# DLRM tower: eight small embedding tables fetched by one-hot float32r matmuls through a shared PSUM ring, with single-buffered MLP stages

A Trainium2 kernel in raw Bass, reviewed for correctness before it was run.

## The reference

~~~python
import numpy as np
import jax
import jax.numpy as jnp
def _softmax(x, axis=-1):
    return jax.nn.softmax(x, axis=axis)
def _gelu(x):
    return jax.nn.gelu(x, approximate=True)
def _silu(x):
    return jax.nn.silu(x)
def _sigmoid(x):
    return jax.nn.sigmoid(x)
def _layernorm(x, axis=-1, eps=1e-05):
    m = jnp.mean(x, axis=axis, keepdims=True)
    v = jnp.var(x, axis=axis, keepdims=True)
    return (x - m) / jnp.sqrt(v + eps)
def _scatter_add(tgt, idx, src, axis=0):
    return tgt.at[idx].add(src)
def _segment_sum(src, seg, n):
    return jax.ops.segment_sum(src, seg, n)
kernel_name = 'mk_dlrm_tower_d1_rec_r8_315771'
def setup_inputs(seed: int=0):
    np.random.seed(seed)
    _w = jnp.asarray
    def _rec_inputs():
        import jax
        import jax.numpy as jnp
        _tk = jax.random.key(seed)
        ids = jnp.stack([jax.random.randint(jax.random.fold_in(_tk, 200 + f), (512,), 0, v, jnp.int32) for f, v in enumerate([12500, 1250, 125000, 12500, 12500, 1250, 1000, 1000, 12500, 1000, 12500, 1250, 12500, 1250, 1000, 12500, 1000, 1000, 1000, 1250, 1250, 12500, 1250, 1250, 1250, 1250])], axis=1)
        tbl_0 = 0.05 * jax.random.normal(jax.random.fold_in(_tk, 500 + 0), (12500, 128), jnp.float32)
        tbl_1 = 0.05 * jax.random.normal(jax.random.fold_in(_tk, 500 + 1), (1250, 128), jnp.float32)
        tbl_2 = 0.05 * jax.random.normal(jax.random.fold_in(_tk, 500 + 2), (125000, 128), jnp.float32)
        tbl_3 = 0.05 * jax.random.normal(jax.random.fold_in(_tk, 500 + 3), (12500, 128), jnp.float32)
        tbl_4 = 0.05 * jax.random.normal(jax.random.fold_in(_tk, 500 + 4), (12500, 128), jnp.float32)
        tbl_5 = 0.05 * jax.random.normal(jax.random.fold_in(_tk, 500 + 5), (1250, 128), jnp.float32)
        tbl_6 = 0.05 * jax.random.normal(jax.random.fold_in(_tk, 500 + 6), (1000, 128), jnp.float32)
        tbl_7 = 0.05 * jax.random.normal(jax.random.fold_in(_tk, 500 + 7), (1000, 128), jnp.float32)
        tbl_8 = 0.05 * jax.random.normal(jax.random.fold_in(_tk, 500 + 8), (12500, 128), jnp.float32)
        tbl_9 = 0.05 * jax.random.normal(jax.random.fold_in(_tk, 500 + 9), (1000, 128), jnp.float32)
        tbl_10 = 0.05 * jax.random.normal(jax.random.fold_in(_tk, 500 + 10), (12500, 128), jnp.float32)
        tbl_11 = 0.05 * jax.random.normal(jax.random.fold_in(_tk, 500 + 11), (1250, 128), jnp.float32)
        tbl_12 = 0.05 * jax.random.normal(jax.random.fold_in(_tk, 500 + 12), (12500, 128), jnp.float32)
        tbl_13 = 0.05 * jax.random.normal(jax.random.fold_in(_tk, 500 + 13), (1250, 128), jnp.float32)
        tbl_14 = 0.05 * jax.random.normal(jax.random.fold_in(_tk, 500 + 14), (1000, 128), jnp.float32)
        tbl_15 = 0.05 * jax.random.normal(jax.random.fold_in(_tk, 500 + 15), (12500, 128), jnp.float32)
        tbl_16 = 0.05 * jax.random.normal(jax.random.fold_in(_tk, 500 + 16), (1000, 128), jnp.float32)
        tbl_17 = 0.05 * jax.random.normal(jax.random.fold_in(_tk, 500 + 17), (1000, 128), jnp.float32)
        tbl_18 = 0.05 * jax.random.normal(jax.random.fold_in(_tk, 500 + 18), (1000, 128), jnp.float32)
        tbl_19 = 0.05 * jax.random.normal(jax.random.fold_in(_tk, 500 + 19), (1250, 128), jnp.float32)
        tbl_20 = 0.05 * jax.random.normal(jax.random.fold_in(_tk, 500 + 20), (1250, 128), jnp.float32)
        tbl_21 = 0.05 * jax.random.normal(jax.random.fold_in(_tk, 500 + 21), (12500, 128), jnp.float32)
        tbl_22 = 0.05 * jax.random.normal(jax.random.fold_in(_tk, 500 + 22), (1250, 128), jnp.float32)
        tbl_23 = 0.05 * jax.random.normal(jax.random.fold_in(_tk, 500 + 23), (1250, 128), jnp.float32)
        tbl_24 = 0.05 * jax.random.normal(jax.random.fold_in(_tk, 500 + 24), (1250, 128), jnp.float32)
        tbl_25 = 0.05 * jax.random.normal(jax.random.fold_in(_tk, 500 + 25), (1250, 128), jnp.float32)
        _rk = jax.random.fold_in(_tk, 7)
        r_dense_features = 7.22013e-05 + 1.00017 * jax.random.normal(jax.random.fold_in(_rk, 101), (512, 128), jnp.float32)
        W_top1 = 0.0456912 * jax.random.normal(jax.random.fold_in(_tk, 801), (479, 512), jnp.float32)
        W_top2 = 0.0441942 * jax.random.normal(jax.random.fold_in(_tk, 802), (512, 256), jnp.float32)
        W_top3 = 0.0625 * jax.random.normal(jax.random.fold_in(_tk, 803), (256, 1), jnp.float32)
        b_top1 = jnp.zeros((512,), jnp.float32)
        b_top2 = jnp.zeros((256,), jnp.float32)
        return (r_dense_features, ids, tbl_0, tbl_1, tbl_2, tbl_3, tbl_4, tbl_5, tbl_6, tbl_7, tbl_8, tbl_9, tbl_10, tbl_11, tbl_12, tbl_13, tbl_14, tbl_15, tbl_16, tbl_17, tbl_18, tbl_19, tbl_20, tbl_21, tbl_22, tbl_23, tbl_24, tbl_25, W_top1, b_top1, W_top2, b_top2, W_top3)
    r_dense_features, ids, tbl_0, tbl_1, tbl_2, tbl_3, tbl_4, tbl_5, tbl_6, tbl_7, tbl_8, tbl_9, tbl_10, tbl_11, tbl_12, tbl_13, tbl_14, tbl_15, tbl_16, tbl_17, tbl_18, tbl_19, tbl_20, tbl_21, tbl_22, tbl_23, tbl_24, tbl_25, W_top1, b_top1, W_top2, b_top2, W_top3 = _rec_inputs()
    def _L0_rec_setup():
        import jax, jax.numpy as jnp
        import numpy as np
        FEATURE_NUM = 27
        key = jax.random.key(seed)
        k1, k2 = jax.random.split(key)
        B, N, D = (8192, FEATURE_NUM - 1, 128)
        dense_features = jax.random.normal(k1, (B, D), dtype=jnp.float32)
        sparse_features = jax.random.normal(k2, (B, N, D), dtype=jnp.float32)
        return {'dense_features': dense_features, 'sparse_features': sparse_features}
    _L0_rec_all = _L0_rec_setup()
    _L0_rec_in = {k: v for k, v in _L0_rec_all.items() if k in ()}
    del _L0_rec_all
    return {'r_dense_features': r_dense_features, 'ids': ids, 'tbl_0': tbl_0, 'tbl_1': tbl_1, 'tbl_2': tbl_2, 'tbl_3': tbl_3, 'tbl_4': tbl_4, 'tbl_5': tbl_5, 'tbl_6': tbl_6, 'tbl_7': tbl_7, 'tbl_8': tbl_8, 'tbl_9': tbl_9, 'tbl_10': tbl_10, 'tbl_11': tbl_11, 'tbl_12': tbl_12, 'tbl_13': tbl_13, 'tbl_14': tbl_14, 'tbl_15': tbl_15, 'tbl_16': tbl_16, 'tbl_17': tbl_17, 'tbl_18': tbl_18, 'tbl_19': tbl_19, 'tbl_20': tbl_20, 'tbl_21': tbl_21, 'tbl_22': tbl_22, 'tbl_23': tbl_23, 'tbl_24': tbl_24, 'tbl_25': tbl_25, 'W_top1': W_top1, 'b_top1': b_top1, 'W_top2': W_top2, 'b_top2': b_top2, 'W_top3': W_top3}
def reference(r_dense_features, ids, tbl_0, tbl_1, tbl_2, tbl_3, tbl_4, tbl_5, tbl_6, tbl_7, tbl_8, tbl_9, tbl_10, tbl_11, tbl_12, tbl_13, tbl_14, tbl_15, tbl_16, tbl_17, tbl_18, tbl_19, tbl_20, tbl_21, tbl_22, tbl_23, tbl_24, tbl_25, W_top1, b_top1, W_top2, b_top2, W_top3):
    import jax
    import jax.numpy as jnp
    def _L0_rec_ref(dense_features, sparse_features):
        import jax, jax.numpy as jnp
        import numpy as np
        FEATURE_NUM = 27
        combined = jnp.concatenate([dense_features[:, None, :], sparse_features], axis=1)
        interactions = jnp.einsum('bfd,bgd->bfg', combined, combined)
        iu, ju = jnp.triu_indices(FEATURE_NUM, k=1)
        return interactions[:, iu, ju]
    e = jnp.stack([tbl_0[ids[:, 0]], tbl_1[ids[:, 1]], tbl_2[ids[:, 2]], tbl_3[ids[:, 3]], tbl_4[ids[:, 4]], tbl_5[ids[:, 5]], tbl_6[ids[:, 6]], tbl_7[ids[:, 7]], tbl_8[ids[:, 8]], tbl_9[ids[:, 9]], tbl_10[ids[:, 10]], tbl_11[ids[:, 11]], tbl_12[ids[:, 12]], tbl_13[ids[:, 13]], tbl_14[ids[:, 14]], tbl_15[ids[:, 15]], tbl_16[ids[:, 16]], tbl_17[ids[:, 17]], tbl_18[ids[:, 18]], tbl_19[ids[:, 19]], tbl_20[ids[:, 20]], tbl_21[ids[:, 21]], tbl_22[ids[:, 22]], tbl_23[ids[:, 23]], tbl_24[ids[:, 24]], tbl_25[ids[:, 25]]], axis=1)
    z = _L0_rec_ref(r_dense_features, e)
    z = z.reshape(z.shape[0], -1)
    h = jnp.concatenate([z, r_dense_features], axis=1)
    h = jnp.maximum(h @ W_top1 + b_top1, 0.0)
    h = jnp.maximum(h @ W_top2 + b_top2, 0.0)
    y = h @ W_top3
    return y
_drawn_inputs = setup_inputs
def setup_inputs(seed=0):
    import zlib
    import numpy as np
    out = dict(_drawn_inputs(seed))
    spreads = {'b_top1': (0.0, 0.1), 'b_top2': (0.0, 0.1)}
    factors = {}
    for name, (base, spread) in spreads.items():
        noise = np.random.default_rng([zlib.crc32(name.encode()), seed]).standard_normal(out[name].shape)
        drawn = base * np.exp(spread * noise) if base else spread * noise
        out[name] = jnp.asarray(drawn.astype(out[name].dtype))
    for name, factor in factors.items():
        out[name] = (out[name] * factor).astype(out[name].dtype)
    return out
~~~

## The kernel before

This version passed the check below.

~~~python
import concourse.bass as bass
from concourse import mybir
from contextlib import ExitStack
def dlrm_tower(nc, ids, dense, tables, w1_pairs, w1_dense, b1, w2, b2, w3, out):
    fp32 = mybir.dt.float32
    ALU = mybir.AluOpType
    ACT = mybir.ActivationFunctionType
    P = 128
    BATCH = out.shape[1]
    TILES = BATCH // P
    D = dense.shape[1]
    NT = len(tables)
    NF = NT + 1
    QUAD = 4
    NQ = -(-NF // QUAD)
    SHIFTS = NF // 2
    PITCH = NF + SHIFTS
    KI = 9
    KP = NF // KI
    H1, H2 = w1_dense.shape[1], w2.shape[1]
    M1, M2 = H1 // P, H2 // P
    BLK = 32
    QUADRANTS = P // BLK
    def quad_features(q):
        return range(QUAD * q, min(QUAD * q + QUAD, NF))
    def quad_samples_sem(q):
        return 16 * sum(1 for f in quad_features(q) if f > 0)
    ctx = ExitStack()
    with ctx:
        def sb(name, shape, dt=fp32):
            return ctx.enter_context(nc.sbuf_tensor(name, shape, dt))
        def ps(name, shape):
            return ctx.enter_context(nc.psum_tensor(name, shape, fp32))
        def sem(name):
            return ctx.enter_context(nc.semaphore(name))
        ids_sb = sb("ids_sb", [P, TILES, NT], mybir.dt.int32)
        emb = sb("emb", [P, TILES, NF, D])
        identity = sb("identity", [P, P])
        feat_t = sb("feat_t", [P, TILES, P * NF + BLK - NF])
        feat_v = feat_t[:, :, 0:P * NF].rearrange("p t (b f) -> p t b f", f=NF)
        pairs = sb("pairs", [P, BLK * PITCH])
        packed = sb("packed", [P, 2, NF * SHIFTS])
        pairs_t = sb("pairs_t", [KI * SHIFTS, TILES, KP, P])
        h1_t = sb("h1_t", [P, TILES, M1, P])
        h2_t = sb("h2_t", [P, TILES, M2, P])
        y_row = sb("y_row", [1, BATCH])
        w1p_sb = sb("w1p_sb", [KI * SHIFTS, KP, H1])
        w1d_sb = sb("w1d_sb", [P, H1])
        w2_sb = sb("w2_sb", [P, M1, H2])
        w3_sb = sb("w3_sb", [P, M2])
        b1_sb = sb("b1_sb", [P, M1])
        b2_sb = sb("b2_sb", [P, M2])
        tr_ps = [ps(f"tr_ps{i}", [P, QUAD, P]) for i in range(2)]
        gram_ps = ps("gram_ps", [P, BLK, BLK])
        h1_ps = [ps(f"h1_ps{i}", [P, QUAD, P]) for i in range(2)]
        y_bank = ps("y_bank", [P, QUAD, P])
        pairs_t_ps = ps("pairs_t_ps", [P, QUAD, P])
        h2_ps = [y_bank[:, 0, :], pairs_t_ps[:, QUAD - 1, :]]
        y_ps = y_bank[0:1, 1, :]
        ids_in = sem("ids_in")
        dense_in = sem("dense_in")
        weights_in = sem("weights_in")
        identity_zero = sem("identity_zero")
        identity_ready = sem("identity_ready")
        tail_zero = sem("tail_zero")
        gathered = [[sem(f"gathered_{t}_{q}") for q in range(NQ)] for t in range(TILES)]
        quad_transposed = sem("quad_transposed")
        quad_copied = [sem("quad_copied_dve"), sem("quad_copied_act")]
        gram_ready = sem("gram_ready")
        pairs_ready = sem("pairs_ready")
        packed_ready = sem("packed_ready")
        pairs_transposed = sem("pairs_transposed")
        pairs_t_ready = sem("pairs_t_ready")
        h1_summed = sem("h1_summed")
        h1_ready = [sem("h1_ready_dve"), sem("h1_ready_act")]
        h2_summed = sem("h2_summed")
        h2_ready = [sem("h2_ready_dve"), sem("h2_ready_act")]
        y_summed = sem("y_summed")
        y_ready = sem("y_ready")
        y_out = sem("y_out")
        block = ctx.enter_context(nc.Block())
        @block.sync
        def _(sp):
            sp.dma_start(ids_sb[:], ids).then_inc(ids_in, 16)
            sp.dma_start(emb[:, :, 0, :], dense.rearrange("(t p) d -> p t d", p=P)).then_inc(dense_in, 16)
            for dst, src in ((w1p_sb[:], w1_pairs), (w1d_sb[:], w1_dense),
                             (w2_sb[:], w2.rearrange("(k p) n -> p k n", p=P)),
                             (b1_sb[:], b1), (b2_sb[:], b2), (w3_sb[:], w3)):
                sp.dma_start(dst, src).then_inc(weights_in, 16)
            sp.wait_ge(y_ready, TILES)
            sp.dma_start(out, y_row[:]).then_inc(y_out, 16)
            sp.wait_ge(y_out, 16)
        @block.gpsimd
        def _(pool):
            nc.gpsimd.memset(feat_t[:, :, P * NF:], 0.0).then_inc(tail_zero, 1)
            nc.gpsimd.memset(identity[:], 0.0).then_inc(identity_zero, 1)
            pool.wait_ge(identity_zero, 1)
            nc.gpsimd.affine_select(out=identity[:], in_=identity[:], compare_op=ALU.not_equal, fill=1.0,
                                    base=0, pattern=[[-1, P]], channel_multiplier=1).then_inc(identity_ready, 1)
            pool.wait_ge(ids_in, 16)
            for t in range(TILES):
                for q in range(NQ):
                    for f in quad_features(q):
                        if f > 0:
                            pool.indirect_dma_start(
                                emb[:, t, f, :], None, tables[f - 1],
                                bass.IndirectOffsetOnAxis(ap=ids_sb[:, t, f - 1:f], axis=0),
                            ).then_inc(gathered[t][q], 16)
        def copy_quad(eng, copy, n):
            t, q = divmod(n, NQ)
            fs = quad_features(q)
            eng.wait_ge(quad_transposed, n + 1)
            copy(feat_v[:, t, :, fs[0]:fs[-1] + 1].rearrange("p b f -> p f b"),
                 tr_ps[n % 2][:, 0:len(fs), :]).then_inc(quad_copied[n % 2], 1)
        @block.vector
        def _(dve):
            def mlp_steps(t):
                dve.wait_ge(pairs_transposed, t + 1)
                nc.vector.tensor_copy(pairs_t[:, t, :, :], pairs_t_ps[0:KI * SHIFTS, 0:KP, :]).then_inc(
                    pairs_t_ready, 1)
                for m in range(0, M1, 2):
                    if t == 0 and m == 0:
                        dve.wait_ge(weights_in, 96)
                    dve.wait_ge(h1_summed, M1 * t + m + 1)
                    nc.vector.tensor_scalar(h1_t[:, t, m, :], h1_ps[m % 2][:, m // 2, :], b1_sb[:, m:m + 1], 0.0,
                                            ALU.add, ALU.max).then_inc(h1_ready[0], 1)
                dve.wait_ge(h2_summed, M2 * t + 1)
                nc.vector.tensor_scalar(h2_t[:, t, 0, :], h2_ps[0], b2_sb[:, 0:1], 0.0,
                                        ALU.add, ALU.max).then_inc(h2_ready[0], 1)
                dve.wait_ge(y_summed, t + 1)
                nc.vector.tensor_copy(y_row[:, t * P:(t + 1) * P], y_ps).then_inc(y_ready, 1)
            for t in range(TILES):
                for n in range(t * NQ, (t + 1) * NQ):
                    if n % 2 == 0:
                        copy_quad(dve, nc.vector.tensor_copy, n)
                dve.wait_ge(gram_ready, t + 1)
                if t >= 1:
                    dve.wait_ge(packed_ready, t)
                by_j = gram_ps[:].rearrange("p g j -> p j g")
                to_j = pairs[:].rearrange("p (i j) -> p j i", j=PITCH)
                nc.vector.transpose(to_j[:, 1:NF, :], by_j[:, 1:NF, :])
                nc.vector.transpose(to_j[:, NF:PITCH, :], by_j[:, 0:SHIFTS, :]).then_inc(pairs_ready, 1)
                dve.wait_ge(pairs_ready, t + 1)
                if t >= 2:
                    dve.wait_ge(pairs_transposed, t - 1)
                rows = pairs[:, 1:1 + NF * (PITCH + 1)].rearrange("p (i s) -> p i s", i=NF)
                nc.vector.tensor_copy(packed[:, t % 2, :].rearrange("p (i s) -> p i s", i=NF),
                                      rows[:, :, 0:SHIFTS]).then_inc(packed_ready, 1)
                mlp_steps(t)
        @block.scalar
        def _(act):
            act.wait_ge(weights_in, 96)
            for t in range(TILES):
                for n in range(t * NQ, (t + 1) * NQ):
                    if n % 2 == 1:
                        copy_quad(act, nc.scalar.copy, n)
                for m in range(1, M1, 2):
                    act.wait_ge(h1_summed, M1 * t + m + 1)
                    nc.scalar.activation(h1_t[:, t, m, :], h1_ps[m % 2][:, m // 2, :], ACT.Relu,
                                         bias=b1_sb[:, m:m + 1]).then_inc(h1_ready[1], 1)
                act.wait_ge(h2_summed, M2 * t + 2)
                nc.scalar.activation(h2_t[:, t, 1, :], h2_ps[1], ACT.Relu,
                                     bias=b2_sb[:, 1:2]).then_inc(h2_ready[1], 1)
        @block.tensor
        def _(pe):
            pe.wait_ge(identity_ready, 1)
            pe.wait_ge(dense_in, 16)
            pe.wait_ge(tail_zero, 1)
            for t in range(TILES):
                for n in range(t * NQ, (t + 1) * NQ):
                    q = n - t * NQ
                    pe.wait_ge(gathered[t][q], quad_samples_sem(q))
                    if n >= 2:
                        pe.wait_ge(quad_copied[n % 2], n // 2)
                    for k, f in enumerate(quad_features(q)):
                        last = nc.tensor.transpose(tr_ps[n % 2][:, k, :], emb[:, t, f, :], identity[:])
                    last.then_inc(quad_transposed, 1)
                n = (t + 1) * NQ
                pe.wait_ge(quad_copied[0], (n + 1) // 2)
                pe.wait_ge(quad_copied[1], n // 2)
                if t >= 1:
                    pe.wait_ge(pairs_ready, t)
                for g in range(BLK):
                    for c in range(QUADRANTS):
                        at = (BLK * c + g) * NF
                        last = nc.tensor.matmul(gram_ps[BLK * c:BLK * (c + 1), g, 0:NF],
                                                feat_t[:, t, at:at + BLK], feat_t[:, t, at:at + NF],
                                                start=True, stop=True)
                last.then_inc(gram_ready, 1)
                pe.wait_ge(packed_ready, t + 1)
                if t >= 1:
                    pe.wait_ge(h2_ready[1], t)
                for k in range(KP):
                    last = nc.tensor.transpose(pairs_t_ps[0:KI * SHIFTS, k, :],
                                               packed[:, t % 2, KI * SHIFTS * k:KI * SHIFTS * (k + 1)],
                                               identity[:])
                last.then_inc(pairs_transposed, 1)
                if t == 0:
                    pe.wait_ge(weights_in, 96)
                pe.wait_ge(pairs_t_ready, t + 1)
                for m in range(M1):
                    if t >= 1 or m >= 2:
                        pe.wait_ge(h1_ready[m % 2], (M1 // 2) * t + m // 2)
                    units = slice(m * P, (m + 1) * P)
                    nc.tensor.matmul(h1_ps[m % 2][:, m // 2, :], w1d_sb[:, units], feat_v[:, t, :, 0],
                                     start=True, stop=False)
                    for k in range(KP):
                        last = nc.tensor.matmul(h1_ps[m % 2][:, m // 2, :], w1p_sb[:, k, units], pairs_t[:, t, k, :],
                                                start=False, stop=(k == KP - 1))
                    last.then_inc(h1_summed, 1)
                for m in range(M2):
                    if t >= 1 and m == 0:
                        pe.wait_ge(y_ready, t)
                    for k in range(M1):
                        if m == 0:
                            pe.wait_ge(h1_ready[k % 2], (M1 // 2) * t + k // 2 + 1)
                        last = nc.tensor.matmul(h2_ps[m], w2_sb[:, k, m * P:(m + 1) * P], h1_t[:, t, k, :],
                                                start=(k == 0), stop=(k == M1 - 1))
                    last.then_inc(h2_summed, 1)
                for k in range(M2):
                    pe.wait_ge(h2_ready[k], t + 1)
                    last = nc.tensor.matmul(y_ps, w3_sb[:, k:k + 1], h2_t[:, t, k, :],
                                            start=(k == 0), stop=(k == M2 - 1))
                last.then_inc(y_summed, 1)
_TABLES = 26
_FEATURES = _TABLES + 1
def _pair_rows():
    import numpy as _np
    row = {}
    for a in range(_FEATURES):
        for b in range(a + 1, _FEATURES):
            row[a, b] = len(row)
    rows = [row[min(i, (i + s) % _FEATURES), max(i, (i + s) % _FEATURES)]
            for i in range(_FEATURES) for s in range(1, _FEATURES // 2 + 1)]
    return _np.array(rows)
def kernel(**inputs):
    import numpy as _np
    import concourse.bacc as _bacc
    from concourse import mybir as _mybir
    from concourse.bass_utils import run_bass_kernel_spmd as _run
    ids = _np.asarray(inputs["ids"])
    w1 = _np.asarray(inputs["W_top1"])
    batch = ids.shape[0]
    rows = _pair_rows()
    laid_out = {
        "ids": ids.reshape(batch // 128, 128, _TABLES).transpose(1, 0, 2),
        "dense": _np.asarray(inputs["r_dense_features"]),
        "w1_pairs": w1[rows].reshape(3, len(rows) // 3, -1).transpose(1, 0, 2),
        "w1_dense": w1[len(rows):],
        "b1": _np.asarray(inputs["b_top1"]).reshape(-1, 128).T,
        "w2": _np.asarray(inputs["W_top2"]),
        "b2": _np.asarray(inputs["b_top2"]).reshape(-1, 128).T,
        "w3": _np.asarray(inputs["W_top3"]).reshape(-1, 128).T,
    }
    for f in range(_TABLES):
        laid_out[f"tbl_{f}"] = _np.asarray(inputs[f"tbl_{f}"])
    nc = _bacc.Bacc("TRN2", target_bir_lowering=False, num_devices=1)
    arrays, aps = {}, {}
    for name, a in laid_out.items():
        a = _np.ascontiguousarray(a)
        arrays[f"in_{name}_dram"] = a
        aps[name] = nc.dram_tensor(f"in_{name}_dram", a.shape, _mybir.dt.from_np(a.dtype),
                                   kind="ExternalInput").ap()
    out = nc.dram_tensor("out_dram", (1, batch), _mybir.dt.float32, kind="ExternalOutput").ap()
    dlrm_tower(nc, aps["ids"], aps["dense"], [aps[f"tbl_{f}"] for f in range(_TABLES)],
               aps["w1_pairs"], aps["w1_dense"], aps["b1"], aps["w2"], aps["b2"], aps["w3"], out)
    r = _run(nc, [arrays], core_ids=[0])
    return r.results[0]["out_dram"].reshape(batch, 1)
~~~

## The change

The kernel cuts the number of indirect gathers by fetching eight small tables for batch tiles 1 to 3 on TensorE. Each table is loaded whole, split into a float32r high part and a float32r remainder, and multiplied by one-hot columns that VectorE builds from the ids. The result arrives already transposed in a three-bank PSUM ring, shared with the ordinary feature transposes and drained by ScalarE into `feat_t`. The selected tables move to the end of the feature order, and the rows of `W_top1` are permuted to match.

~~~diff
--- before.py
+++ after.py
@@ -1,9 +1,11 @@
 import concourse.bass as bass
 from concourse import mybir
 from contextlib import ExitStack
-def dlrm_tower(nc, ids, dense, tables, w1_pairs, w1_dense, b1, w2, b2, w3, out):
+def dlrm_tower(nc, ids, picked_ids, dense, tables, w1_pairs, w1_dense, b1, w2, b2, w3, out):
     fp32 = mybir.dt.float32
+    fp32r = mybir.dt.float32r
+    int32 = mybir.dt.int32
     ALU = mybir.AluOpType
     ACT = mybir.ActivationFunctionType
     P = 128
     BATCH = out.shape[1]
@@ -11,21 +13,38 @@
     D = dense.shape[1]
     NT = len(tables)
     NF = NT + 1
     QUAD = 4
-    NQ = -(-NF // QUAD)
+    NS = picked_ids.shape[0]
+    TS = TILES - picked_ids.shape[1] // P
+    picked_tables = tables[NT - NS:]
+    TROWS = 125
+    CHUNKS = [tbl.shape[0] // TROWS for tbl in picked_tables]
+    KMAX = max(CHUNKS)
+    SLOTS = 12
     SHIFTS = NF // 2
     PITCH = NF + SHIFTS
     KI = 9
     KP = NF // KI
     H1, H2 = w1_dense.shape[1], w2.shape[1]
     M1, M2 = H1 // P, H2 // P
     BLK = 32
     QUADRANTS = P // BLK
-    def quad_features(q):
-        return range(QUAD * q, min(QUAD * q + QUAD, NF))
-    def quad_samples_sem(q):
-        return 16 * sum(1 for f in quad_features(q) if f > 0)
+    def quads(t):
+        n = NF if t < TS else NF - NS
+        return [range(f, min(f + QUAD, n)) for f in range(0, n, QUAD)]
+    SELECT_AFTER = {(0, 1): [0], (0, 2): [1], (0, 3): [2], (0, 5): [3], (0, "gram"): [4],
+                    (1, 0): [5], (1, 1): [6], (1, 2): [7]}
+    SELECT_AFTER = {k: [s for s in v if s < NS] for k, v in SELECT_AFTER.items()}
+    RING = 3
+    turn = {}
+    for t in range(TILES):
+        for q in range(len(quads(t))):
+            turn["quad", t, q] = len(turn)
+            for s in SELECT_AFTER.get((t, q), []):
+                turn["select", s] = len(turn)
+        for s in SELECT_AFTER.get((t, "gram"), []):
+            turn["select", s] = len(turn)
     ctx = ExitStack()
     with ctx:
         def sb(name, shape, dt=fp32):
             return ctx.enter_context(nc.sbuf_tensor(name, shape, dt))
@@ -39,34 +58,50 @@
         feat_t = sb("feat_t", [P, TILES, P * NF + BLK - NF])
         feat_v = feat_t[:, :, 0:P * NF].rearrange("p t (b f) -> p t b f", f=NF)
         pairs = sb("pairs", [P, BLK * PITCH])
         packed = sb("packed", [P, 2, NF * SHIFTS])
-        pairs_t = sb("pairs_t", [KI * SHIFTS, TILES, KP, P])
-        h1_t = sb("h1_t", [P, TILES, M1, P])
-        h2_t = sb("h2_t", [P, TILES, M2, P])
+        pairs_t = sb("pairs_t", [KI * SHIFTS, KP, P])
+        h1_t = sb("h1_t", [P, M1, P])
+        h2_t = sb("h2_t", [P, M2, P])
+        ids_all = sb("ids_all", [P, 2, (TILES - TS) * P], int32)
+        row_int = [sb(f"row_int{k}", [TROWS, k], int32) for k in sorted(set(CHUNKS))]
+        row_of = {k: sb(f"row_of{k}", [TROWS, k]) for k in sorted(set(CHUNKS))}
+        table_raw = sb("table_raw", [TROWS, 2, KMAX * D])
+        table_hi = sb("table_hi", [TROWS, 2, KMAX * D], fp32r)
+        table_lo = sb("table_lo", [TROWS, 2, KMAX * D], fp32r)
+        one_hot = sb("one_hot", [TROWS, SLOTS, (TILES - TS) * P], fp32r)
         y_row = sb("y_row", [1, BATCH])
         w1p_sb = sb("w1p_sb", [KI * SHIFTS, KP, H1])
         w1d_sb = sb("w1d_sb", [P, H1])
         w2_sb = sb("w2_sb", [P, M1, H2])
         w3_sb = sb("w3_sb", [P, M2])
         b1_sb = sb("b1_sb", [P, M1])
         b2_sb = sb("b2_sb", [P, M2])
-        tr_ps = [ps(f"tr_ps{i}", [P, QUAD, P]) for i in range(2)]
+        ring = [ps(f"ring{i}", [P, QUAD, P]) for i in range(RING)]
         gram_ps = ps("gram_ps", [P, BLK, BLK])
-        h1_ps = [ps(f"h1_ps{i}", [P, QUAD, P]) for i in range(2)]
-        y_bank = ps("y_bank", [P, QUAD, P])
         pairs_t_ps = ps("pairs_t_ps", [P, QUAD, P])
-        h2_ps = [y_bank[:, 0, :], pairs_t_ps[:, QUAD - 1, :]]
-        y_ps = y_bank[0:1, 1, :]
+        mlp_ps = [ps(f"mlp_ps{i}", [P, QUAD, P]) for i in range(2)]
+        h1_ps = [mlp_ps[m % 2][:, m // 2, :] for m in range(M1)]
+        h2_ps = [mlp_ps[m][:, 2, :] for m in range(M2)]
+        y_ps = mlp_ps[0][0:1, 3, :]
         ids_in = sem("ids_in")
         dense_in = sem("dense_in")
         weights_in = sem("weights_in")
         identity_zero = sem("identity_zero")
         identity_ready = sem("identity_ready")
         tail_zero = sem("tail_zero")
-        gathered = [[sem(f"gathered_{t}_{q}") for q in range(NQ)] for t in range(TILES)]
-        quad_transposed = sem("quad_transposed")
-        quad_copied = [sem("quad_copied_dve"), sem("quad_copied_act")]
+        gathered = [[sem(f"gathered_{t}_{q}") for q in range(len(quads(t)))] for t in range(TILES)]
+        ring_filled = sem("ring_filled")
+        ring_copied = sem("ring_copied")
+        rows_numbered = sem("rows_numbered")
+        row_of_ready = sem("row_of_ready")
+        ids_all_in = [sem(f"ids_all_in{i}") for i in range(2)]
+        table_in = [sem(f"table_in{i}") for i in range(2)]
+        hi_ready = sem("hi_ready")
+        lo_ready = sem("lo_ready")
+        one_hot_ready = sem("one_hot_ready")
+        one_hot_used = sem("one_hot_used")
+        ids_all_used = sem("ids_all_used")
         gram_ready = sem("gram_ready")
         pairs_ready = sem("pairs_ready")
         packed_ready = sem("packed_ready")
         pairs_transposed = sem("pairs_transposed")
@@ -81,59 +116,83 @@
         block = ctx.enter_context(nc.Block())
         @block.sync
         def _(sp):
             sp.dma_start(ids_sb[:], ids).then_inc(ids_in, 16)
+            def load_table(s):
+                if s >= 2:
+                    sp.wait_ge(ids_all_used, s - 1)
+                sp.dma_start(ids_all[:, s % 2, :],
+                             picked_ids[s:s + 1, :].to_broadcast([P, picked_ids.shape[1]])).then_inc(
+                                 ids_all_in[s % 2], 16)
+                n = CHUNKS[s]
+                rows = picked_tables[s].rearrange("(p k) d -> p (k d)", k=n)
+                for a, b in ((0, 112), (112, TROWS)):
+                    sp.dma_start(table_raw[a:b, s % 2, 0:n * D], rows[a:b, :]).then_inc(table_in[s % 2], 16)
+            load_table(0)
             sp.dma_start(emb[:, :, 0, :], dense.rearrange("(t p) d -> p t d", p=P)).then_inc(dense_in, 16)
+            if NS > 1:
+                load_table(1)
             for dst, src in ((w1p_sb[:], w1_pairs), (w1d_sb[:], w1_dense),
                              (w2_sb[:], w2.rearrange("(k p) n -> p k n", p=P)),
                              (b1_sb[:], b1), (b2_sb[:], b2), (w3_sb[:], w3)):
                 sp.dma_start(dst, src).then_inc(weights_in, 16)
+            for s in range(2, NS):
+                load_table(s)
             sp.wait_ge(y_ready, TILES)
             sp.dma_start(out, y_row[:]).then_inc(y_out, 16)
             sp.wait_ge(y_out, 16)
         @block.gpsimd
         def _(pool):
             nc.gpsimd.memset(feat_t[:, :, P * NF:], 0.0).then_inc(tail_zero, 1)
             nc.gpsimd.memset(identity[:], 0.0).then_inc(identity_zero, 1)
+            for rows in row_int:
+                nc.gpsimd.iota(rows[:], pattern=[[1, rows.shape[1]]], base=0,
+                               channel_multiplier=rows.shape[1]).then_inc(rows_numbered, 1)
             pool.wait_ge(identity_zero, 1)
             nc.gpsimd.affine_select(out=identity[:], in_=identity[:], compare_op=ALU.not_equal, fill=1.0,
                                     base=0, pattern=[[-1, P]], channel_multiplier=1).then_inc(identity_ready, 1)
             pool.wait_ge(ids_in, 16)
             for t in range(TILES):
-                for q in range(NQ):
-                    for f in quad_features(q):
+                for q, features in enumerate(quads(t)):
+                    for f in features:
                         if f > 0:
                             pool.indirect_dma_start(
                                 emb[:, t, f, :], None, tables[f - 1],
                                 bass.IndirectOffsetOnAxis(ap=ids_sb[:, t, f - 1:f], axis=0),
                             ).then_inc(gathered[t][q], 16)
-        def copy_quad(eng, copy, n):
-            t, q = divmod(n, NQ)
-            fs = quad_features(q)
-            eng.wait_ge(quad_transposed, n + 1)
-            copy(feat_v[:, t, :, fs[0]:fs[-1] + 1].rearrange("p b f -> p f b"),
-                 tr_ps[n % 2][:, 0:len(fs), :]).then_inc(quad_copied[n % 2], 1)
         @block.vector
         def _(dve):
-            def mlp_steps(t):
-                dve.wait_ge(pairs_transposed, t + 1)
-                nc.vector.tensor_copy(pairs_t[:, t, :, :], pairs_t_ps[0:KI * SHIFTS, 0:KP, :]).then_inc(
-                    pairs_t_ready, 1)
-                for m in range(0, M1, 2):
-                    if t == 0 and m == 0:
-                        dve.wait_ge(weights_in, 96)
-                    dve.wait_ge(h1_summed, M1 * t + m + 1)
-                    nc.vector.tensor_scalar(h1_t[:, t, m, :], h1_ps[m % 2][:, m // 2, :], b1_sb[:, m:m + 1], 0.0,
-                                            ALU.add, ALU.max).then_inc(h1_ready[0], 1)
-                dve.wait_ge(h2_summed, M2 * t + 1)
-                nc.vector.tensor_scalar(h2_t[:, t, 0, :], h2_ps[0], b2_sb[:, 0:1], 0.0,
-                                        ALU.add, ALU.max).then_inc(h2_ready[0], 1)
-                dve.wait_ge(y_summed, t + 1)
-                nc.vector.tensor_copy(y_row[:, t * P:(t + 1) * P], y_ps).then_inc(y_ready, 1)
+            def make_one_hot(s):
+                n, before = CHUNKS[s], sum(CHUNKS[:s])
+                dve.wait_ge(ids_all_in[s % 2], 16 * (s // 2 + 1))
+                for k in range(n):
+                    if k == 2:
+                        dve.wait_ge(hi_ready, s + 1)
+                        nc.vector.tensor_tensor(table_lo[:, s % 2, 0:n * D], table_raw[:, s % 2, 0:n * D],
+                                                table_hi[:, s % 2, 0:n * D].bitcast(fp32),
+                                                ALU.subtract).then_inc(lo_ready, 1)
+                    c = before + k
+                    if c >= SLOTS:
+                        dve.wait_ge(one_hot_used, c - SLOTS + 1)
+                    last = nc.vector.tensor_scalar(one_hot[:, c % SLOTS, :], ids_all[0:TROWS, s % 2, :],
+                                                   row_of[n][:, k:k + 1], None, ALU.is_equal)
+                    last.then_inc(one_hot_ready, 1)
+                dve.wait_ge(one_hot_ready, before + n)
+                dve.wait_ge(lo_ready, s + 1)
+                dve.sem_inc(ids_all_used, 1)
+            def select_slot(key):
+                for s in SELECT_AFTER.get(key, []):
+                    if s + 1 < NS:
+                        make_one_hot(s + 1)
+            dve.wait_ge(rows_numbered, len(row_int))
+            for rows in row_int:
+                last = nc.vector.tensor_copy(row_of[rows.shape[1]][:], rows[:])
+                last.then_inc(row_of_ready, 1)
+            dve.wait_ge(row_of_ready, len(row_int))
+            make_one_hot(0)
             for t in range(TILES):
-                for n in range(t * NQ, (t + 1) * NQ):
-                    if n % 2 == 0:
-                        copy_quad(dve, nc.vector.tensor_copy, n)
+                for q in range(len(quads(t))):
+                    select_slot((t, q))
                 dve.wait_ge(gram_ready, t + 1)
                 if t >= 1:
                     dve.wait_ge(packed_ready, t)
                 by_j = gram_ps[:].rearrange("p g j -> p j g")
@@ -145,40 +204,93 @@
                     dve.wait_ge(pairs_transposed, t - 1)
                 rows = pairs[:, 1:1 + NF * (PITCH + 1)].rearrange("p (i s) -> p i s", i=NF)
                 nc.vector.tensor_copy(packed[:, t % 2, :].rearrange("p (i s) -> p i s", i=NF),
                                       rows[:, :, 0:SHIFTS]).then_inc(packed_ready, 1)
-                mlp_steps(t)
+                select_slot((t, "gram"))
+                dve.wait_ge(pairs_transposed, t + 1)
+                nc.vector.tensor_copy(pairs_t[:], pairs_t_ps[0:KI * SHIFTS, 0:KP, :]).then_inc(pairs_t_ready, 1)
+                for m in range(0, M1, 2):
+                    if t == 0 and m == 0:
+                        dve.wait_ge(weights_in, 96)
+                    dve.wait_ge(h1_summed, M1 * t + m + 1)
+                    nc.vector.tensor_scalar(h1_t[:, m, :], h1_ps[m], b1_sb[:, m:m + 1], 0.0,
+                                            ALU.add, ALU.max).then_inc(h1_ready[0], 1)
+                dve.wait_ge(h2_summed, M2 * t + 1)
+                nc.vector.tensor_scalar(h2_t[:, 0, :], h2_ps[0], b2_sb[:, 0:1], 0.0,
+                                        ALU.add, ALU.max).then_inc(h2_ready[0], 1)
+                dve.wait_ge(y_summed, t + 1)
+                nc.vector.tensor_copy(y_row[:, t * P:(t + 1) * P], y_ps).then_inc(y_ready, 1)
         @block.scalar
         def _(act):
+            def round_table(s):
+                act.wait_ge(table_in[s % 2], 32 * (s // 2 + 1))
+                if s >= 2:
+                    act.wait_ge(ring_filled, turn["select", s - 2] + 1)
+                nc.scalar.copy(table_hi[:, s % 2, 0:CHUNKS[s] * D],
+                               table_raw[:, s % 2, 0:CHUNKS[s] * D]).then_inc(hi_ready, 1)
+            def select_slot(key):
+                for s in SELECT_AFTER.get(key, []):
+                    n = turn["select", s]
+                    act.wait_ge(ring_filled, n + 1)
+                    nc.scalar.copy(feat_v[:, TS:TILES, :, NF - NS + s],
+                                   ring[n % RING][:, 0:TILES - TS, :]).then_inc(ring_copied, 1)
+                    if s + 2 < NS:
+                        round_table(s + 2)
+            for s in range(min(2, NS)):
+                round_table(s)
             act.wait_ge(weights_in, 96)
             for t in range(TILES):
-                for n in range(t * NQ, (t + 1) * NQ):
-                    if n % 2 == 1:
-                        copy_quad(act, nc.scalar.copy, n)
+                for q, features in enumerate(quads(t)):
+                    n = turn["quad", t, q]
+                    act.wait_ge(ring_filled, n + 1)
+                    nc.scalar.copy(feat_v[:, t, :, features[0]:features[-1] + 1].rearrange("p b f -> p f b"),
+                                   ring[n % RING][:, 0:len(features), :]).then_inc(ring_copied, 1)
+                    select_slot((t, q))
+                select_slot((t, "gram"))
                 for m in range(1, M1, 2):
                     act.wait_ge(h1_summed, M1 * t + m + 1)
-                    nc.scalar.activation(h1_t[:, t, m, :], h1_ps[m % 2][:, m // 2, :], ACT.Relu,
+                    nc.scalar.activation(h1_t[:, m, :], h1_ps[m], ACT.Relu,
                                          bias=b1_sb[:, m:m + 1]).then_inc(h1_ready[1], 1)
                 act.wait_ge(h2_summed, M2 * t + 2)
-                nc.scalar.activation(h2_t[:, t, 1, :], h2_ps[1], ACT.Relu,
+                nc.scalar.activation(h2_t[:, 1, :], h2_ps[1], ACT.Relu,
                                      bias=b2_sb[:, 1:2]).then_inc(h2_ready[1], 1)
         @block.tensor
         def _(pe):
+            def ring_free(n):
+                if n >= RING:
+                    pe.wait_ge(ring_copied, n - RING + 1)
+            def select_slot(key):
+                for s in SELECT_AFTER.get(key, []):
+                    n, before = turn["select", s], sum(CHUNKS[:s])
+                    ring_free(n)
+                    for k in range(CHUNKS[s]):
+                        c = before + k
+                        pe.wait_ge(one_hot_ready, c + 1)
+                        if k == 0:
+                            pe.wait_ge(hi_ready, s + 1)
+                            pe.wait_ge(lo_ready, s + 1)
+                        for part in (table_hi, table_lo):
+                            last = nc.tensor.matmul(ring[n % RING][:, 0:TILES - TS, :],
+                                                    part[:, s % 2, k * D:(k + 1) * D], one_hot[:, c % SLOTS, :],
+                                                    start=(k == 0 and part is table_hi),
+                                                    stop=(k == CHUNKS[s] - 1 and part is table_lo))
+                        last.then_inc(one_hot_used, 1)
+                    pe.wait_ge(one_hot_used, before + CHUNKS[s])
+                    pe.sem_inc(ring_filled, 1)
             pe.wait_ge(identity_ready, 1)
             pe.wait_ge(dense_in, 16)
             pe.wait_ge(tail_zero, 1)
             for t in range(TILES):
-                for n in range(t * NQ, (t + 1) * NQ):
-                    q = n - t * NQ
-                    pe.wait_ge(gathered[t][q], quad_samples_sem(q))
-                    if n >= 2:
-                        pe.wait_ge(quad_copied[n % 2], n // 2)
-                    for k, f in enumerate(quad_features(q)):
-                        last = nc.tensor.transpose(tr_ps[n % 2][:, k, :], emb[:, t, f, :], identity[:])
-                    last.then_inc(quad_transposed, 1)
-                n = (t + 1) * NQ
-                pe.wait_ge(quad_copied[0], (n + 1) // 2)
-                pe.wait_ge(quad_copied[1], n // 2)
+                for q, features in enumerate(quads(t)):
+                    n = turn["quad", t, q]
+                    pe.wait_ge(gathered[t][q], 16 * sum(1 for f in features if f > 0))
+                    ring_free(n)
+                    for k, f in enumerate(features):
+                        last = nc.tensor.transpose(ring[n % RING][:, k, :], emb[:, t, f, :], identity[:])
+                    last.then_inc(ring_filled, 1)
+                    select_slot((t, q))
+                gathered_last = turn["quad", t, len(quads(t)) - 1]
+                pe.wait_ge(ring_copied, 1 + (gathered_last if t < TS else max(gathered_last, turn.get(("select", NS - 1), 0))))
                 if t >= 1:
                     pe.wait_ge(pairs_ready, t)
                 for g in range(BLK):
                     for c in range(QUADRANTS):
@@ -186,11 +298,12 @@
                         last = nc.tensor.matmul(gram_ps[BLK * c:BLK * (c + 1), g, 0:NF],
                                                 feat_t[:, t, at:at + BLK], feat_t[:, t, at:at + NF],
                                                 start=True, stop=True)
                 last.then_inc(gram_ready, 1)
+                select_slot((t, "gram"))
                 pe.wait_ge(packed_ready, t + 1)
                 if t >= 1:
-                    pe.wait_ge(h2_ready[1], t)
+                    pe.wait_ge(pairs_t_ready, t)
                 for k in range(KP):
                     last = nc.tensor.transpose(pairs_t_ps[0:KI * SHIFTS, k, :],
                                                packed[:, t % 2, KI * SHIFTS * k:KI * SHIFTS * (k + 1)],
                                                identity[:])
@@ -198,60 +311,68 @@
                 if t == 0:
                     pe.wait_ge(weights_in, 96)
                 pe.wait_ge(pairs_t_ready, t + 1)
                 for m in range(M1):
-                    if t >= 1 or m >= 2:
+                    if m >= 2:
                         pe.wait_ge(h1_ready[m % 2], (M1 // 2) * t + m // 2)
+                    elif t >= 1:
+                        pe.wait_ge([y_ready, h2_ready[1]][m], t)
                     units = slice(m * P, (m + 1) * P)
-                    nc.tensor.matmul(h1_ps[m % 2][:, m // 2, :], w1d_sb[:, units], feat_v[:, t, :, 0],
-                                     start=True, stop=False)
+                    nc.tensor.matmul(h1_ps[m], w1d_sb[:, units], feat_v[:, t, :, 0], start=True, stop=False)
                     for k in range(KP):
-                        last = nc.tensor.matmul(h1_ps[m % 2][:, m // 2, :], w1p_sb[:, k, units], pairs_t[:, t, k, :],
+                        last = nc.tensor.matmul(h1_ps[m], w1p_sb[:, k, units], pairs_t[:, k, :],
                                                 start=False, stop=(k == KP - 1))
                     last.then_inc(h1_summed, 1)
                 for m in range(M2):
-                    if t >= 1 and m == 0:
-                        pe.wait_ge(y_ready, t)
+                    pe.wait_ge(h1_ready[m], (M1 // 2) * (t + 1))
                     for k in range(M1):
                         if m == 0:
                             pe.wait_ge(h1_ready[k % 2], (M1 // 2) * t + k // 2 + 1)
-                        last = nc.tensor.matmul(h2_ps[m], w2_sb[:, k, m * P:(m + 1) * P], h1_t[:, t, k, :],
+                        last = nc.tensor.matmul(h2_ps[m], w2_sb[:, k, m * P:(m + 1) * P], h1_t[:, k, :],
                                                 start=(k == 0), stop=(k == M1 - 1))
                     last.then_inc(h2_summed, 1)
                 for k in range(M2):
                     pe.wait_ge(h2_ready[k], t + 1)
-                    last = nc.tensor.matmul(y_ps, w3_sb[:, k:k + 1], h2_t[:, t, k, :],
+                    last = nc.tensor.matmul(y_ps, w3_sb[:, k:k + 1], h2_t[:, k, :],
                                             start=(k == 0), stop=(k == M2 - 1))
                 last.then_inc(y_summed, 1)
 _TABLES = 26
 _FEATURES = _TABLES + 1
+_P = 128
+_SELECTED = (6, 7, 9, 14, 16, 17, 18, 1)
+_SELECTED_FROM = 1
+_ORDER = tuple(f for f in range(_TABLES) if f not in _SELECTED) + _SELECTED
 def _pair_rows():
     import numpy as _np
     row = {}
     for a in range(_FEATURES):
         for b in range(a + 1, _FEATURES):
             row[a, b] = len(row)
-    rows = [row[min(i, (i + s) % _FEATURES), max(i, (i + s) % _FEATURES)]
-            for i in range(_FEATURES) for s in range(1, _FEATURES // 2 + 1)]
+    feature = (0,) + tuple(f + 1 for f in _ORDER)
+    rows = []
+    for i in range(_FEATURES):
+        for s in range(1, _FEATURES // 2 + 1):
+            rows.append(row[tuple(sorted((feature[i], feature[(i + s) % _FEATURES])))])
     return _np.array(rows)
 def kernel(**inputs):
     import numpy as _np
     import concourse.bacc as _bacc
     from concourse import mybir as _mybir
     from concourse.bass_utils import run_bass_kernel_spmd as _run
-    ids = _np.asarray(inputs["ids"])
+    ids = _np.asarray(inputs["ids"])[:, list(_ORDER)]
     w1 = _np.asarray(inputs["W_top1"])
     batch = ids.shape[0]
     rows = _pair_rows()
     laid_out = {
-        "ids": ids.reshape(batch // 128, 128, _TABLES).transpose(1, 0, 2),
+        "ids": ids.reshape(batch // _P, _P, _TABLES).transpose(1, 0, 2),
+        "picked_ids": ids[_SELECTED_FROM * _P:, _TABLES - len(_SELECTED):].T,
         "dense": _np.asarray(inputs["r_dense_features"]),
         "w1_pairs": w1[rows].reshape(3, len(rows) // 3, -1).transpose(1, 0, 2),
         "w1_dense": w1[len(rows):],
-        "b1": _np.asarray(inputs["b_top1"]).reshape(-1, 128).T,
+        "b1": _np.asarray(inputs["b_top1"]).reshape(-1, _P).T,
         "w2": _np.asarray(inputs["W_top2"]),
-        "b2": _np.asarray(inputs["b_top2"]).reshape(-1, 128).T,
-        "w3": _np.asarray(inputs["W_top3"]).reshape(-1, 128).T,
+        "b2": _np.asarray(inputs["b_top2"]).reshape(-1, _P).T,
+        "w3": _np.asarray(inputs["W_top3"]).reshape(-1, _P).T,
     }
     for f in range(_TABLES):
         laid_out[f"tbl_{f}"] = _np.asarray(inputs[f"tbl_{f}"])
     nc = _bacc.Bacc("TRN2", target_bir_lowering=False, num_devices=1)
@@ -261,8 +382,8 @@
         arrays[f"in_{name}_dram"] = a
         aps[name] = nc.dram_tensor(f"in_{name}_dram", a.shape, _mybir.dt.from_np(a.dtype),
                                    kind="ExternalInput").ap()
     out = nc.dram_tensor("out_dram", (1, batch), _mybir.dt.float32, kind="ExternalOutput").ap()
-    dlrm_tower(nc, aps["ids"], aps["dense"], [aps[f"tbl_{f}"] for f in range(_TABLES)],
+    dlrm_tower(nc, aps["ids"], aps["picked_ids"], aps["dense"], [aps[f"tbl_{f}"] for f in _ORDER],
                aps["w1_pairs"], aps["w1_dense"], aps["b1"], aps["w2"], aps["b2"], aps["w3"], out)
     r = _run(nc, [arrays], core_ids=[0])
     return r.results[0]["out_dram"].reshape(batch, 1)
~~~

## The check

The check is the build for the chip, then a run in the instruction-level simulator with its race detector on. The run must end, and the outputs must be finite and agree with the reference within bounds. The ways it can end:

A. it passes
B. a data race: two accesses to the same memory (SBUF, PSUM or DRAM) that nothing orders, a PSUM bank conflict among them
C. a semaphore race: a wait that different increments can meet, or an increment or clear that is not ordered with a wait and can change what the wait sees
D. deadlock or hang: instructions wait on each other for ever, whether the build finds the cycle, the simulator stops, or the run times out
E. NaN or inf turns up in an output or on the way
F. wrong values: finite, but they differ from the reference by more than the check allows
G. a read of memory that was never written or still holds another tile's data, or an access out of bounds
H. the build refuses the kernel: no space, an operand or instruction that the hardware rules do not allow, or a check of the builder such as low-precision accumulation
I. the chip stops the program with an error

## The review, before the run

**Sizes.** `NS`=8, `TS`=1, `CHUNKS`=[8]*7+[10]. Tile 0 has 7 quads and tiles 1–3 have 5 each. SBUF comes to about 190,900 bytes per partition, under the roughly 208 KiB usable. PSUM is 3 ring + 2 gram + 1 `pairs_t_ps` + 2 `mlp_ps` = 8 banks, exactly full. About 55 semaphores are used.

**Ring.** Turns: quads 0, 1, s0=2, q2=3, s1=4, q3=5, s2=6, q4=7, q5=8, s3=9, q6=10, s4=11. Tile 1 then has 12, s5=13, 14, s6=15, 16, s7=17, 18, 19.
- PE and ACT both walk this order.
- `pe.wait_ge(ring_copied, n - RING + 1)` guarantees turn n-3 is drained before its bank is rewritten.
- The gram waits are 11, 20, 25 and 30. Turn 17, the last select, is covered before tile 1's gram.

**`ring_filled` has two kinds of increment.** Transposes increment it on completion; selects use `pe.sem_inc(ring_filled, 1)`, which the sequencer performs. Before that comes `pe.wait_ge(one_hot_used, before + CHUNKS[s])`, met only when the last select matmul completes. The PSUM page of the Trainium skill says matmuls complete in program order, so earlier transposes have already counted. Transposes after the `sem_inc` are issued later. The increments are ordered.

**`one_hot`, 12 slots.** Chunk c waits `one_hot_used` ≥ c-11, so its slot's previous matmuls are done. The last chunk of table s needs at most 8s-4 uses (54 of 56 for s=7). `make_one_hot(s)` therefore never needs select s, and no cycle forms.

**`table_raw` and `ids_all`, two slots.** Load s waits `ids_all_used` ≥ s-1. That increment follows DVE waits on `one_hot_ready` and `lo_ready`, and DVE has also waited `hi_ready`. Both readers of `table_raw` are finished. The same chain puts load s's increments of `table_in[s % 2]` and `ids_all_in[s % 2]` after the earlier waits on them. Two DMAs per table give 32, matching `32 * (s // 2 + 1)`.

**`table_hi` and `table_lo`.** `round_table(s)` waits for select s-2 through `ring_filled`. PE had waited `lo_ready`, so DVE's read of the old high part is done too. The `table_lo` rewrite follows `hi_ready` ≥ s+1, so it inherits that order.

**Deadlock walk.**
- SP issues all weights before its first `ids_all_used` wait, so ACT's `weights_in` wait is met.
- ACT's `round_table(s+2)` needs only `make_one_hot(s)`, already complete because select s ran.
- `make_one_hot(5)`, after `packed_ready`, needs 36 uses. Select 4 supplies 40 and precedes PE's `packed_ready` wait.

**MLP banks.**
- `h1_ps[m+2]` waits for the reader of `h1_ps[m]`.
- h2 waits `h1_ready[m]` ≥ 2(t+1), so every h1 reader has left that bank.
- y waits `h2_ready[0]`; the next tile's h1 waits `y_ready` or `h2_ready[1]`.
- Accumulation groups sharing a bank are sequential, so no `start=True` cuts off an open group.
- `h1_t`, `h2_t` and `pairs_t` may be single-buffered, because each rewrite waits on PE work issued after the last read.

**Indices.** Partition p, chunk k holds row p*n+k, and the iota produces the same number. Column b maps to sample 128+b, copied to tile 1+b//128. Feature 19+s is `tables[18+s]`. `_pair_rows` sorts the original feature numbers, so weights follow the permutation. Unused `emb` slots in tiles 1–3 are never read, and only 125 written partitions enter the selects.

**Numerics.** Ids below 1250 are exact in fp32. The one-hot picks a single row, and high plus remainder recovers nearly all fp32 bits. All three float32r operands are written as float32r by ACT or DVE.

**Least trust.** The builder's view of the new matmul: float32r operands, K=125, a three-dimensional output `[:, 0:TILES - TS, :]` against a two-dimensional moving operand. Its 384 columns fit a bank and are contiguous, and M=128 fills the array. A stricter operand check is the main remaining risk; after it comes the detector's treatment of `sem_inc`.

A 79%, B 3%, C 5%, D 2%, E 1%, F 3%, G 1%, H 5%, I 1%.

Forecast: A.

## The result

The version passed the check.

## Why

No earlier try and no run with a part left out is shown. The evidence is the pass itself, read against the code. Every slip below is not run.

**Ring of three banks.** PE and ACT follow the same `turn` numbers, 0 to 29. PE rewrites a bank only after `pe.wait_ge(ring_copied, n - RING + 1)`, so turn n-3 has been drained. Asking for one copy fewer would let PE write a bank that ACT may still be reading, which is a race.

**Signal after a select.** `pe.sem_inc(ring_filled, 1)` follows `pe.wait_ge(one_hot_used, before + CHUNKS[s])`. The low-part matmul of each chunk raises that count on completion. Without the wait, the sequencer could raise `ring_filled` while matmuls were in flight, and ACT could copy an unfinished sum.

**Gram.** Tile 1's wait is `1 + max(19, 17)`, or 20 copies. Since ACT copies in turn order, this covers select 7 at turn 17 and all earlier selects. Tile 0's wait of 11 need not cover select 4 at turn 11, since selects write only `TS:TILES`.

**Table slots.** SP reloads a slot after `ids_all_used`, which DVE raises only after `dve.wait_ge(one_hot_ready, before + n)` and `dve.wait_ge(lo_ready, s + 1)`. The subtract itself waited for `hi_ready`, so both readers of `table_raw` are done. Without the `lo_ready` wait, the order of the reload after the subtract would rest on the later one-hot instructions in VectorE's in-order queue, which `one_hot_ready` counts, and not on the subtract's own completion.

ACT may rewrite `table_hi` because `select_slot` waits for select s before it calls `round_table(s + 2)`. The second `ring_filled` wait inside `round_table` asks for the same value and adds nothing at that place.

**DMA counts.** Each slot has its own `table_in`, and a table adds 2 × 16 = 32. With one semaphore for both slots, table 1's increments could help meet table 0's wait. The Trainium skill's page "DMA: Bandwidth & Descriptors" describes such early completions.

**Order on SP.** The six weight loads precede the loop `for s in range(2, NS)`. Suppose that loop came first:
- SP would stop in `load_table(4)` at `ids_all_used` ≥ 3, ahead of the weight DMAs.
- DVE would stand in `make_one_hot(2)` at `hi_ready` ≥ 3, ahead of its third `ids_all_used`.
- ACT would stand at `act.wait_ge(weights_in, 96)`, ahead of `round_table(2)`.

SP would wait for DVE, DVE for ACT, and ACT for SP: a deadlock.

**MLP banks.** h1 for m=0 and m=2, h2 for m=0, and y share `mlp_ps[0]`. `pe.wait_ge(h1_ready[m], (M1 // 2) * (t + 1))` holds h2 until every h1 reader has left its bank. Without it, h2's first matmul would need only `h1_ready[0]` ≥ 2t+1 and could write while DVE read `h1_ps[2]`, a PSUM bank conflict. The next tile returns to the two banks after `y_ready` and `h2_ready[1]`.

**Values.** Partition p, chunk k holds table row p·n+k, the number that `iota` produces. `_pair_rows` maps through `feature`, so the weights follow `_ORDER`. Using the old positions there would pair products with the wrong weight rows.

**Not settled.** The pass shows that the float32r operands were accepted and the error stayed within bounds. It gives neither the error's size nor whether the high part alone would have sufficed. It says nothing about speed.

## On a chip

How a chip rounds float32r operands, and so how much of each row the high and low products recover there, is left open; nothing shown states it. The orderings rest on semaphore waits in the code and on each engine working through its instructions in order, but no chip run is shown.

## The review in hindsight

The forecast was right. The deciding step was the treatment of `ring_filled`. The review saw that the semaphore has two kinds of increment and found the wait on `one_hot_used` that makes the sequencer's increment follow the finished matmuls. It then followed the counts for the 12 one-hot slots, the two table slots and the MLP banks, rather than taking the new waits on trust.

It put the least trust in the float32r matmul with K=125 and a three-dimensional output. The build accepted that form.

One statement goes beyond its support: "high plus remainder recovers nearly all fp32 bits". No width for float32r is given in the code or in any tool message, so this was an assumption. The pass shows only that the result met the bound.

The review also did not mention that the `ring_filled` wait inside `round_table` repeats the one `select_slot` has just made. That does not affect the verdict.

## What to carry to other kernels

When a sequencer-side increment such as `sem_inc` announces engine work, look for a wait just before it on a count that the last engine instruction raises at completion. When buffers shrink to a few slots, name every reader of a slot and follow the release back to each one. When one PSUM bank serves several stages, check that each stage waits for the last reader of the whole bank, not just of its own columns. For DMAs into alternating slots, check that each slot has its own semaphore and that the wait equals the full sum of increments.
